# A change to a kernel

A Trainium2 kernel in raw Bass. Each change is traced through the code before it is run; then its result is given, and at the end why.

## The inputs

From the reference program:

~~~python
kernel_name = 'mk_xattn_ffn_d1_seqx_r4_6bf2ae'
~~~

The reference program's inputs, by name, type and shape:

~~~text
x: float32 [32, 256, 256]
fside_BxSxS_0: float32 [32, 256, 256]
ctx_1024: float32 [32, 256, 256]
mask_Bx16xSxS_bk1: bool [32, 16, 256, 256]
L0_xattn_Wq: float32 [1024, 256]
L0_xattn_bq: float32 [1024]
L0_xattn_Wk: float32 [1024, 256]
L0_xattn_bk: float32 [1024]
L0_xattn_Wgk: float32 [1024, 256]
L0_xattn_bgk: float32 [1024]
L0_xattn_Wv: float32 [1024, 256]
L0_xattn_bv: float32 [1024]
L0_xattn_Wgv: float32 [1024, 256]
L0_xattn_bgv: float32 [1024]
L0_xattn_Wo: float32 [256, 1024]
L0_xattn_bo: float32 [256]
L0_ffn_kernel: bfloat16 [256, 256]
L0_ffn_input_scale: float32 [1]
L0_ffn_kernel_scale: float32 [1]
L0_ffn_bias: bfloat16 [256]
~~~

## The kernel

This version passes the check below. Parts that the changes do not touch are left out, as marked.

~~~python
from contextlib import ExitStack
import concourse.bass as bass
from concourse import mybir
F32 = mybir.dt.float32
F32R = mybir.dt.float32r
BF16 = mybir.dt.bfloat16
FP8E5 = mybir.dt.float8e5
U8 = mybir.dt.uint8
U32 = mybir.dt.uint32
ALU = mybir.AluOpType
ACT = mybir.ActivationFunctionType
AX_X = mybir.AxisListType.X
P = 128
B, S, D, H = 32, 256, 256, 16
DK = 64
NK = 2 * S
QT = S // P
DT = D // P
KT = NK // P
GH = 4
NG = H // GH
GW = GH * DK
SCORE_SCALE = -1.0 / DK ** 0.5
LN_EPS = 1e-5
MASK_WEIGHT = 2.0 ** 116
E4_MAGIC = 1.5 * 2.0 ** 20
# ... lines 27 to 44 stand in the diff
    def kept(place, chunk):
# ... lines 46 to 52 stand in the diff
KV = ("k0", "k1", "v0", "v1")
K_KINDS = ("k0", "k1")
V_KINDS = ("v0", "v1")
ZQ = ("zt_next", "q")
assert (H - 1, "B") not in PLACES
def count_before(b, kinds):
    per = sum(kind in kinds for kind, _ in STEADY)
    head = sum(kind in kinds for kind, _ in PROLOGUE)
    if isinstance(b, int) and b == 0:
        return head
    return per * b + (head + sum(kind in kinds for kind, _ in FIRST) - per)
# ... lines 64 to 69 stand in the diff
        self.b, self.at = b, chunks_of(first, last)
        self.order = list(self.at)
    def before(self, place, kinds=ALL_KINDS):
        n = sum(self.at[p][0] in kinds for p in self.order[:self.order.index(place)])
        return count_before(self.b, kinds) + n
    def through(self, kind, group, kinds=ALL_KINDS):
        for p in self.order:
            if self.at[p] == (kind, group):
                return self.before(p, kinds) + 1
        raise KeyError(kind)
def xattn_ffn_kernel(nc, x, side_t, ctx_t, mask, wq_t, bq, wk_t, bk, wgk_t, bgk, wv_t, bv, wgv_t, bgv,
                     wo_t, bo, ffn_w, s_in, s_k, ffn_bias, out):
    with ExitStack() as ctx:
        def sb(name, shape, dt):
            return ctx.enter_context(nc.sbuf_tensor(name, shape, dt))
        def psum(name, shape, dt=F32):
            return ctx.enter_context(nc.psum_tensor(name, shape, dt))
        def sem(name):
            return ctx.enter_context(nc.semaphore(name))
        names = ["q", "k", "gk", "v", "gv"]
        w_hi = {n: sb(f"w{n}_hi", [P, DT, H * DK], F32R) for n in names}
        w_lo = {n: sb(f"w{n}_lo", [P, DT, H * DK], F32R) for n in names}
        wo_sb = sb("wo_sb", [P, H * DK // P, D], F32)
        ffn_q = sb("ffn_q", [P, DT, D], BF16)
        v_bias = sb("v_bias", [P, 2, H * DK], F32)
        qk_bias = sb("qk_bias", [P, 3, H * DK // P], F32)
# ... lines 96 to 98 left out
        ident = sb("ident", [P, P], F32)
        ident_bf = sb("ident_bf", [P, P], BF16)
        mask_weight = sb("mask_weight", [P, P], BF16)
        side_raw = sb("side_raw", [P, DT, S], F32)
        kv_hi = sb("kv_hi", [P, DT, NK], F32R)
        kv_lo = sb("kv_lo", [P, DT, NK], F32R)
        x_sb = sb("x_sb", [P, QT, D], F32)
        xbo = sb("xbo", [P, QT, D], F32)
        zt_hi = sb("zt_hi", [P, DT, S], F32R)
        zt_lo = sb("zt_lo", [P, DT, S], F32R)
        o_t = sb("o_t", [P, H // 2, S], F32)
# ... lines 110 to 116 left out
        stats = sb("stats", [P, 2, QT, 6], F32)
        mv = sb("mv", [P, 2, QT, 2], F32)
# ... lines 119 to 142 stand in the diff
        w_split = sem("w_split")
        w_hi_done = sem("w_hi_done")
        consts_loaded = sem("consts_loaded")
        wo_loaded = sem("wo_loaded")
        ident_zero = sem("ident_zero")
# ... lines 148 to 154 stand in the diff
        x_loaded = sem("x_loaded")
        out_stored = sem("out_stored")
        scores_done = sem("scores_done")
        pt_full = sem("pt_full")
        o_full = sem("o_full")
        misc_full = sem("misc_full")
# ... lines 161 to 168 stand in the diff
        pthi_done = sem("pthi_done")
        ptlo_done = sem("ptlo_done")
        olo_done = sem("olo_done")
        o_done = sem("o_done")
        min_done = sem("min_done")
        recip_done = sem("recip_done")
        norm_done = sem("norm_done")
# ... lines 176 to 191 left out
        f2_done = sem("f2_done")
        out_done = sem("out_done")
# ... lines 194 to 201 stand in the diff
        stage = {n: stages[i % len(stages)] for i, n in enumerate(names)}
        s_in_col, s_k_col, rs_in_col, rs_k_col, ss_col = (scales[:, i:i + 1] for i in range(5))
# ... lines 204 to 214 stand in the diff
            engine.wait_ge(semaphore, value)
            engine.sem_inc(waits_passed[name], 1)
        @block.sync
        def _(sp):
            def load_mask(b, n):
                if not (isinstance(b, int) and b == 0 and n < 2):
                    wait_apart(sp, "sp", scores_done, H * b + GH * (n - 1))
                src = one(mask, b).rearrange("o p n -> (o p) n")
                sp.dma_start(mask_sb[:, n % 2, :],
                             src[:, n * GH * QT * S:(n + 1) * GH * QT * S]).then_inc(mask_loaded[n % 2], 16)
            def one(ap, b):
                return ap[b:b + 1] if isinstance(b, int) else ap[bass.ds(b, 1)]
            def load_x(b):
                sp.dma_start(x_sb[:], one(x, b).rearrange("o (t p) d -> p (o t) d", p=P)).then_inc(x_loaded, 16)
            def load_side(b):
                sp.dma_start(side_raw[:],
                             one(side_t, b).rearrange("o (t p) k -> p (o t) k", p=P)).then_inc(side_loaded, 16)
            def load_ctx(b):
                sp.dma_start(scr_b[:].rearrange("p (t k) -> p t k", t=DT),
                             one(ctx_t, b).rearrange("o (t p) k -> p (o t) k", p=P)).then_inc(ctx_loaded, 16)
            def load_weight(n):
                before = names.index(n) - len(stages)
                if before >= 0:
                    sp.wait_ge(w_split, before + 1)
                sp.dma_start(stage[n].rearrange("p (t n) -> p t n", t=DT),
                             w_src[n].rearrange("(t p) n -> p t n", p=P)).then_inc(w_loaded[n], 16)
            def load_const(dst, src):
# ... lines 242 to 261 stand in the diff
            load_weight("k")
            load_weight("gk")
# ... lines 264 to 267 left out
            load_const(s_in_col, row(s_in, 1))
            load_const(s_k_col, row(s_k, 1))
            load_const(v_bias[:, 0, :], row(bv, H * DK))
            load_const(v_bias[:, 1, :], row(bgv, H * DK))
            load_mask(0, 0)
            load_const(bo_rows[:], row(bo, D))
            load_const(fb_rows[:], row(ffn_bias, D))
            load_const(xq[:].rearrange("p (t n) -> p t n", t=DT), ffn_w.rearrange("(t p) n -> p t n", p=P))
            load_mask(0, 1)
            load_weight("v")
# ... lines 278 to 291 stand in the diff
                            load_mask(b, 1)
                        if not last:
                            wait_apart(sp, "sp", kv_split, 2 * (b + 1))
# ... lines 295 to 297 left out
                    if h == 6 and not last:
                        wait_apart(sp, "sp", xbo_done, b + 1)
# ... lines 300 to 302 left out
                    if h == 8:
                        if not last:
                            if not first:
                                wait_apart(sp, "sp", xq_done, b)
                            load_ctx(b + 1)
                    if h == 15 and not first:
# ... lines 309 to 320 stand in the diff
            batch(B - 1, last=True)
            store(B - 1)
            sp.wait_ge(out_stored, 16 * B)
        @block.gpsimd
        def _(pool):
            nc.gpsimd.memset(minus_half[:], -0.5)
            nc.gpsimd.memset(ident[:], 0.0).then_inc(ident_zero, 1)
            pool.wait_ge(ident_zero, 1)
            nc.gpsimd.affine_select(out=ident[:], in_=ident[:], compare_op=ALU.not_equal, fill=1.0, base=0,
# ... lines 330 to 337 left out
            def split_rows(n, part):
                loaded = (side_loaded, ctx_loaded)[part]
                raw = (side_raw[:], scr_b[:].rearrange("p (t k) -> p t k", t=DT))[part]
                keys = slice(part * S, (part + 1) * S)
                wait_apart(pool, "pool", loaded, 16 * n)
                nc.gpsimd.tensor_scalar(kv_hi[:, :, keys], raw, 1.0, 0.0, ALU.mult, ALU.add).then_inc(kvhi_done, 1)
                pool.wait_ge(kvhi_done, 2 * (n - 1) + part + 1)
                nc.gpsimd.tensor_tensor(kv_lo[:, :, keys], raw, kv_hi[:, :, keys].bitcast(F32),
                                        ALU.subtract).then_inc(kv_split, 1)
            def copy_x(b):
                pool.wait_ge(z_done, QT * (b + 1))
# ... lines 349 to 375 stand in the diff
                nc.gpsimd.tensor_scalar(scr_a[:], z2[:], rs_in_col, 1.0, ALU.mult, ALU.mult).then_inc(v_done, 1)
            def finish(b, ff_freed):
                pool.wait_ge(misc_free, ff_freed)
                for t in range(QT):
                    nc.gpsimd.tensor_tensor(f1[:, t, :], f1[:, t, :], fb_rows[:], ALU.add).then_inc(f2_done, 1)
# ... lines 381 to 397 stand in the diff
                        pool.wait_ge(misc_full, c.through("v1", 3))
# ... lines 399 to 410 stand in the diff
                    if h == 14 and not first:
                        finish(b - 1, Chunks(b, first, last).through("ff_prev", 0))
                    if h == 10 and not last:
                        pool.wait_ge(misc_full, c.through("v0", 3))
                        split_rows(b + 2, 0)
            norm(0, 0)
# ... lines 417 to 424 left out
        def _(pe):
            mm = nc.tensor.matmul
            def split_product(dst, a_hi, a_lo, b_hi, b_lo):
                n = 0
                for t in range(DT):
                    for a, c in ((a_hi, b_hi), (a_lo, b_hi), (a_hi, b_lo)):
                        n += 1
                        last = mm(dst, a(t), c(t), start=(n == 1), stop=(n == 3 * DT))
                return last
            def chunk(c, place, first=False):
                kind, n = c.at[place]
                start = c.before(place)
                pe.wait_ge(misc_free, start)
                if kind == "q" and n == 0:
                    pe.wait_ge(zq_ready, c.before(place, ZQ))
# ... lines 440 to 442 left out
            def run_chunk(kind, n, b):
# ... lines 444 to 456 left out
                elif kind in ("v0", "v1"):
# ... lines 458 to 460 left out
                    for i in range(2):
                        keys = slice((2 * half + i) * P, (2 * half + i + 1) * P)
                        dst = ps_misc[:, i * GW:(i + 1) * GW]
                        last = split_product(dst, lambda t: kv_hi[:, t, keys], lambda t: kv_lo[:, t, keys],
                                             lambda t: w_hi[w][:, t, cols], lambda t: w_lo[w][:, t, cols])
                elif kind == "zt_next":
                    pe.wait_ge(z_done, QT * (b + 2))
                    last = transpose_z()
                elif kind in WO:
                    pe.wait_ge(wo_loaded, 16)
                    pe.wait_ge(o_done, H * b)
                    t = WO.index(kind)
                    for p in range(H // 2):
                        last = mm(ps_misc[:, t * D:(t + 1) * D], o_t[:, p, t * P:(t + 1) * P], wo_sb[:, p, :],
                                  start=(p == 0), stop=(p == H // 2 - 1))
                elif kind == "xq_prev":
                    pe.wait_ge(xq_done, b)
                    dst = ps_misc[:, 0:256].bitcast(BF16)
                    for t in range(DT):
                        for q in range(QT):
                            last = nc.tensor.transpose(dst[:, t * S + q * P:t * S + (q + 1) * P],
                                                       xq[:, q * D + t * P:q * D + (t + 1) * P], ident_bf[:])
                elif kind == "ff_prev":
                    for q in range(QT):
                        for t in range(DT):
                            last = mm(ps_misc[:, q * D:(q + 1) * D], xq_t[:, t, q * P:(q + 1) * P], ffn_q[:, t, :],
                                      start=(t == 0), stop=(t == DT - 1))
                return last
            def transpose_z():
                for t in range(DT):
                    for q in range(QT):
# ... lines 492 to 532 stand in the diff
            for j, (kind, n) in enumerate(PROLOGUE[1:]):
                pe.wait_ge(misc_free, j + 1)
                pe.wait_ge(w_split, {"q": 1, "k0": 3, "k1": 3, "v0": 4, "v1": 5}[kind])
                if kind == "q":
                    pe.wait_ge(zq_ready, 1)
                if kind == "k0":
                    pe.wait_ge(kv_split, 2)
# ... lines 540 to 547 stand in the diff
            scores(1, 1, free=False)
            def batch(b, first=False, last=False):
                c = Chunks(b, first, last)
                def do(place):
                    if place in c.at:
                        chunk(c, place)
                for h in range(H):
                    g = H * b + h
                    ahead = h + 2
                    if not (last and ahead >= H):
                        nxt = ahead // GH % NG
                        if ahead % GH == 0:
# ... lines 560 to 592 stand in the diff
                run_chunk(kind, 0, B).then_inc(misc_full, 1)
        @block.scalar
        def _(act):
            def copy_out(kind, n):
                if kind in KV:
                    dst = kv_out[:, KV_TURN.get((kind, n)), :]
                else:
                    dst = zq_out[:]
                if kind == "zt_next":
                    return nc.scalar.copy(dst, ps_misc[:])
                for j in range(2):
                    if kind == "q":
                        bias = qk_bias[:, 0, n * 2 + j:n * 2 + j + 1]
                    else:
                        p = n * 2 + int(kind[1])
                        bias = qk_bias[:, 1 + j, p:p + 1]
                    last = nc.scalar.activation(dst[:, j * S:(j + 1) * S], ps_misc[:, j * S:(j + 1) * S],
                                                ACT.Identity, bias=bias)
                return last
            def chunk(kind, n, before, kv_before, zq_before, b, early=False):
                if kind in V_KINDS:
                    return
                act.wait_ge(misc_full, before + 1)
                if kind in KV:
                    if not (early and kv_before < 2):
                        act.wait_ge(kv_ready, kv_before - 1)
                    copy_out(kind, n).then_inc(misc_free, 1)
                elif kind in ZQ:
# ... lines 621 to 623 left out
                elif kind == "xq_prev":
                    nc.scalar.copy(xq_t[:].rearrange("p t s -> p (t s)"),
                                   ps_misc[:, 0:256].bitcast(BF16)).then_inc(misc_free, 1)
                elif kind == "ff_prev":
                    nc.scalar.activation(f1[:].rearrange("p t d -> p (t d)"), ps_misc[:], ACT.Copy,
                                         scale=ss_col).then_inc(misc_free, 1)
            def zq_his(kind, n, before):
                act.wait_ge(misc_free, before + 1)
# ... lines 632 to 651 stand in the diff
                    act.wait_ge(o_done, g)
                nc.scalar.copy(o_lo[:], ps_o[DK:P, 0:S]).then_inc(olo_done, 1)
            def weight_hi(n):
                act.wait_ge(w_loaded[n], 16)
                nc.scalar.activation(w_hi[n][:].rearrange("p t n -> p (t n)"), stage[n], ACT.Copy,
                                     scale=W_SCALE.get(n, 1.0)).then_inc(w_hi_done, 1)
            hi_after = {"q": ("v",), "k0": ("gv",)}
            weight_hi("q")
            for j, (kind, n) in enumerate(PROLOGUE):
# ... lines 661 to 664 left out
                kv, zq = (sum(k in kinds for k, _ in PROLOGUE[:j]) for kinds in (KV, ZQ))
                chunk(kind, n, j, kv, zq, 0, early=True)
                if kind in ZQ:
                    zq_his(kind, n, j)
                for w in hi_after.get(kind, ()):
                    weight_hi(w)
            exps(0, 0, free=False)
            def batch(b, first=False, last=False):
                c = Chunks(b, first, last)
                def do(place):
                    if place in c.at:
                        chunk(*c.at[place], c.before(place), c.before(place, KV), c.before(place, ZQ), b)
                def his_of(place):
                    if c.at.get(place, ("",))[0] in ZQ:
                        zq_his(*c.at[place], c.before(place))
                for h in range(H):
                    g = H * b + h
                    if not (last and h == H - 1):
# ... lines 683 to 700 stand in the diff
                    chunk(kind, 0, TAIL_AT + j, 0, 0, B)
        @block.vector
        def _(dve):
            V = nc.vector
            def e4m3fn(v, t, dst, n, halves=(0, 1)):
# ... lines 706 to 709 left out
                if 0 in halves:
                    step(1, V.tensor_scalar(t.bitcast(U32), v.bitcast(U32), 0x7F800000, None, ALU.bitwise_and))
                    step(2, V.tensor_scalar(t, t, E4_MIN_NORMAL, E4_MAGIC, ALU.max, ALU.mult))
                    step(3, V.tensor_tensor(v, v, t, ALU.add))
                if 1 not in halves:
                    return None
                step(4, V.tensor_tensor(v, v, t, ALU.subtract))
                step(5, V.scalar_tensor_tensor(out=t, in0=v, scalar=E4_OVERFLOW, in1=v, op0=ALU.mult, op1=ALU.mult))
                return V.scalar_tensor_tensor(out=dst, in0=t, scalar=0.0, in1=v, op0=ALU.mult, op1=ALU.add)
            def zq_los(kind, n, before):
                dve.wait_ge(zq_hi_part, before + 1)
                for hi, lo, src in zq_parts(kind, n):
                    last = V.tensor_tensor(lo, src, hi.bitcast(F32), ALU.subtract)
                last.then_inc(zq_ready, 1)
            def moments(which, src, bn_ready, mv_ready, n):
                for t in range(QT):
                    V.bn_stats(stats[:, which, t, :], src[:, t, :]).then_inc(bn_ready, 1)
                for t in range(QT):
                    wait_apart(dve, "dve", bn_ready, QT * (n - 1) + t + 1)
                    V.bn_aggr(mv[:, which, t, :], stats[:, which, t, :]).then_inc(mv_ready, 1)
            def normalise(which, dst, src, done):
# ... lines 731 to 741 stand in the diff
            def chunk(kind, n, before, kv_before, b):
                if kind in V_KINDS:
                    copy_values(kind, n, before, kv_before)
                elif kind in WO:
                    t = WO.index(kind)
                    dve.wait_ge(misc_full, before + 1)
                    dve.wait_ge(xbo_done, b)
                    if t == 0 and not (isinstance(b, int) and b == 1):
                        dve.wait_ge(out_stored, 16 * (b - 1))
                    V.tensor_tensor(y[:, t, :], ps_misc[:, t * D:(t + 1) * D], xbo[:, t, :],
                                    ALU.add).then_inc(misc_free, 1)
# ... lines 753 to 769 stand in the diff
                e = h % 2
                dst = o_first[:] if h == 0 else o_t[e * DK:(e + 1) * DK, h // 2, :]
                V.tensor_tensor(dst, ps_o[0:DK, 0:S], o_lo[:],
                                ALU.add).then_inc(o_done, 1)
# ... lines 774 to 776 left out
            V.tensor_copy(ident_bf[:], ident[:])
            V.tensor_scalar(mask_weight[:], ident[:], MASK_WEIGHT, None, ALU.mult)
            dve.wait_ge(rstd_x, 1)
            normalise(1, scr_a, x_sb, z_done)
            def weight_lo(i):
                n = names[i]
                hi = w_hi[n][:].rearrange("p t n -> p (t n)")
                dve.wait_ge(w_hi_done, i + 1)
                V.scalar_tensor_tensor(out=w_lo[n][:].rearrange("p t n -> p (t n)"), in0=stage[n],
                                       scalar=W_SCALE.get(n, 1.0), in1=hi.bitcast(F32),
                                       op0=ALU.mult, op1=ALU.subtract).then_inc(w_split, 1)
            weight_lo(0)
            zq_los("zt_next", 0, 0)
            weight_lo(1)
            weight_lo(2)
            dve.wait_ge(consts_loaded, CONSTS)
# ... lines 793 to 802 stand in the diff
            mins(1, 1)
            recip(0, 0)
            def quantise_weights(half):
                v_w, t_w = scr_a[:], y[:].rearrange("p a b -> p (a b)")
                if half == 0:
                    dve.wait_ge(consts_done, 1)
                    V.tensor_scalar(v_w, xq[:], rs_k_col, None, ALU.mult).then_inc(prep_chain, 1)
                    dve.wait_ge(prep_chain, 1)
                e4m3fn(v_w, t_w, ffn_q[:].rearrange("p t n -> p (t n)"), 1, (half,))
            def quantise(b, half):
                if half == 0:
                    dve.wait_ge(v_done, b)
                last = e4m3fn(scr_a[:], scr_b[:], xq[:], b + 1, (half,))
                if half == 1:
                    last.then_inc(xq_done, 1)
# ... lines 818 to 820 left out
            def batch(b, first=False, last=False):
                c = Chunks(b, first, last)
                def do(place):
                    if place in c.at:
                        chunk(*c.at[place], c.before(place), c.before(place, KV), b)
                def los_of(place):
                    if c.at.get(place, ("",))[0] in ZQ:
                        zq_los(*c.at[place], c.before(place, ZQ))
                for h in range(H):
                    g = H * b + h
                    if not (last and h == H - 1):
                        recip((h + 1) % H, g + 1)
                    if not (last and h >= H - 2):
                        mins((h + 2) % H, g + 2)
                    do((h, "A"))
# ... lines 836 to 838 left out
                        normalise(1, scr_a, x_sb, z_done)
# ... lines 840 to 859 stand in the diff
            batch(0, first=True)
# ... lines 861 to 866 stand in the diff
            normalise_y(B)
            quantise(B, 0)
            quantise(B, 1)
def kernel(**inputs):
# ... lines 871 to 875 left out
    m = a["mask_Bx16xSxS_bk1"].reshape(B, H, QT, P, S).transpose(0, 3, 1, 2, 4).reshape(B, P, H * QT * S)
# ... lines 877 to 893 left out
    args.append(nc.dram_tensor("out_dram", (B, S, D), F32, kind="ExternalOutput").ap())
# ... lines 895 to 897 left out
~~~

## The check

Each version is built for the chip and then run in the instruction-level simulator with its race detector on. The run must end, and the outputs must be finite and agree with the reference within bounds. A version can fail by a data race, a semaphore race, a deadlock, NaN or inf, wrong values, a read of memory that it has not written, or a refusal by the build. The simulator fills memory that was never written with NaN and refuses most reads of bytes that still belong to an earlier tile.

## Change 1, to the kernel above

~~~diff
--- before.py
+++ after.py
@@ -27,18 +27,15 @@
 E4_MIN_NORMAL = 2.0 ** -6
 E4_OVERFLOW = 1.69e33
 PLACES = {
-    (0, "A"): ("k0", 1), (0, "B"): ("q", 1), (1, "A"): ("wo0_prev", 0), (1, "B"): ("k1", 1),
-    (2, "A"): ("wo1_prev", 0), (2, "B"): ("q", 2), (3, "A"): ("v0", 1), (3, "B"): ("k0", 2), (4, "A"): ("v1", 1),
-    (5, "A"): ("v0", 2), (5, "B"): ("k1", 2), (6, "A"): ("v1", 2), (6, "B"): ("q", 3), (7, "A"): ("k0", 3),
-    (7, "B"): ("xq_prev", 0), (8, "A"): ("k1", 3), (9, "A"): ("v0", 3), (9, "B"): ("v1", 3),
-    (10, "A"): ("zt_next", 0), (10, "B"): ("ff_prev", 0), (11, "B"): ("q", 0),
-    (12, "A"): ("k0", 0), (12, "B"): ("v0", 0), (13, "B"): ("k1", 0), (15, "A"): ("v1", 0),
+    (0, "A"): ("k0", 1), (0, "B"): ("q", 1), (1, "A"): ("k1", 1), (2, "A"): ("wo0_prev", 0), (2, "B"): ("v0", 1),
+    (3, "A"): ("wo1_prev", 0), (3, "B"): ("v1", 1), (4, "A"): ("q", 2), (4, "B"): ("k0", 2), (5, "A"): ("k1", 2),
+    (5, "B"): ("v0", 2), (6, "B"): ("v1", 2), (7, "A"): ("q", 3), (7, "B"): ("k0", 3), (8, "A"): ("k1", 3),
+    (8, "B"): ("xq_prev", 0), (9, "B"): ("v0", 3), (10, "A"): ("v1", 3), (10, "B"): ("zt_next", 0),
+    (11, "A"): ("ff_prev", 0), (11, "B"): ("q", 0), (12, "A"): ("k0", 0), (12, "B"): ("k1", 0), (13, "B"): ("v0", 0),
+    (14, "B"): ("v1", 0),
 }
-B_EARLY = (1, 2)
-assert all((h, "B") in PLACES and (h + 1, "A") in PLACES for h in B_EARLY)
-LAST_OWN = 10
 SLOT_ORDER = [(h, place) for h in range(H) for place in "AB"]
-PROLOGUE = [("zt_next", 0), ("q", 0), ("k0", 0), ("v0", 0), ("k1", 0), ("v1", 0)]
+PROLOGUE = [("zt_next", 0), ("q", 0), ("k0", 0), ("k1", 0), ("v0", 0), ("v1", 0)]
 WO = ("wo0_prev", "wo1_prev")
 PREV = WO + ("xq_prev", "ff_prev")
 def chunks_of(first, last):
@@ -46,7 +43,8 @@
         kind, group = chunk
         if first and kind in PREV:
             return False
-        return not (last and (kind == "zt_next" or place[0] > LAST_OWN))
+        own = kind in PREV or group > 0
+        return own or not last
     return {place: PLACES[place] for place in SLOT_ORDER if place in PLACES and kept(place, PLACES[place])}
 FIRST = list(chunks_of(True, False).values())
 STEADY = list(chunks_of(False, False).values())
@@ -64,6 +62,9 @@
 ALL_KINDS = KV + ZQ + PREV
 TAIL_AT = count_before(B - 1, ALL_KINDS) + len(chunks_of(False, True))
 TOTAL_CHUNKS = TAIL_AT + len(PREV)
+def pt_turn(pair, e):
+    return 0 if e == 0 else 1 + pair % 2
+KV_AFTER_K1 = len([k for k, _ in STEADY[STEADY.index(("k1", 0)) + 1:] if k in KV])
 KV_TURN = {chunk: i % 2 for i, chunk in enumerate(chunk for chunk in STEADY if chunk[0] in KV)}
 class Chunks:
     def __init__(self, b, first=False, last=False):
@@ -119,24 +120,24 @@
         var_eps = sb("var_eps", [P, 2, QT], F32)
         rstd = sb("rstd", [P, 2, QT], F32)
         minus_half = sb("minus_half", [P, QT], F32)
-        q_hh = sb("q_hh", [P, 2, GH, S], F32R)
-        q_lo = sb("q_lo", [P, 2, GH, S], F32R)
-        k_hl = sb("k_hl", [P, 2, GH, NK], F32R)
+        q_hi = sb("q_hi", [P, 2, GH // 2, S], F32R)
+        q_lo = sb("q_lo", [P, 2, GH // 2, S], F32R)
+        k_hi = sb("k_hi", [P, 2, GH // 2, NK], F32R)
+        k_lo = sb("k_lo", [P, 2, GH // 2, NK], F32R)
         v_hl = sb("v_hl", [P, 2, KT, GH, 2 * DK], F32R)
         mask_sb = sb("mask_sb", [P, 2, GH * QT * S], U8)
-        k_split = sb("k_split", [P, 2, NK], F32R)
         kv_out = sb("kv_out", [P, 2, 512], F32)
         zq_out = sb("zq_out", [P, 512], F32)
-        probs = sb("probs", [P, 2, QT, NK], F32)
-        pt_hi = sb("pt_hi", [P, 2, KT, S], F32R)
-        pt_lo = sb("pt_lo", [P, 2, KT, S], F32R)
-        neg_max = sb("neg_max", [P, 2, QT], F32)
-        sums = sb("sums", [P, 2, QT], F32)
-        recips = sb("recips", [P, 2, QT], F32)
+        probs = sb("probs", [P, 2, 2, NK], F32)
+        pt_hi = sb("pt_hi", [P, 3, KT, S], F32R)
+        pt_lo = sb("pt_lo", [P, 3, KT, S], F32R)
+        neg_max = sb("neg_max", [P, 2, 2], F32)
+        sums = sb("sums", [P, 2, 2], F32)
+        recips = sb("recips", [P, 2, 2], F32)
         o_lo = sb("o_lo", [DK, S], F32)
         o_first = sb("o_first", [DK, S], F32)
-        ps_scores = psum("ps_scores", [P, 2, QT, NK])
-        ps_pt = psum("ps_pt", [P, 2, 2, S])
+        ps_scores = psum("ps_scores", [P, 2, 2, NK])
+        ps_pt = psum("ps_pt", [P, 2, KT, P])
         ps_o = psum("ps_o", [P, 512])
         ps_misc = psum("ps_misc", [P, 512])
         w_loaded = {n: sem(f"w_loaded_{n}") for n in names}
@@ -148,7 +149,6 @@
         ident_done = sem("ident_done")
         consts_done = sem("consts_done")
         prep_chain = sem("prep_chain")
-        zeros_done = sem("zeros_done")
         mask_loaded = [sem("mask_loaded0"), sem("mask_loaded1")]
         side_loaded = sem("side_loaded")
         ctx_loaded = sem("ctx_loaded")
@@ -161,8 +161,6 @@
         misc_free = sem("misc_free")
         kv_hi_part = sem("kv_hi_part")
         kv_ready = sem("kv_ready")
-        k_placed = sem("k_placed")
-        q_placed = sem("q_placed")
         zq_hi_part = sem("zq_hi_part")
         zq_ready = sem("zq_ready")
         exp_done = sem("exp_done")
@@ -194,8 +192,6 @@
         CONSTS = 16 * 10
         W_SCALE = {"q": SCORE_SCALE}
         QUANT_STEPS = 5
-        K_PLACES = 16 * 4
-        Q_PLACES = 16 * 2
         w_src = {"q": wq_t, "k": wk_t, "gk": wgk_t, "v": wv_t, "gv": wgv_t}
         stages = [probs[:].rearrange("p a b c -> p (a b c)"), o_t[:].rearrange("p a b -> p (a b)"),
                   wo_sb[:].rearrange("p a b -> p (a b)")]
@@ -204,11 +200,8 @@
         def zq_parts(kind, n):
             if kind == "zt_next":
                 return [(zt_hi[:].rearrange("p t s -> p (t s)"), zt_lo[:].rearrange("p t s -> p (t s)"), zq_out[:])]
-            hh = q_hh[:, n % 2].rearrange("p (a e) s -> p e a s", e=2)
-            ql = q_lo[:, n % 2].rearrange("p (a e) s -> p e a s", e=2)
-            src = zq_out[:].rearrange("p (a s) -> p a s", s=S)
-            owns = [slice(e * DK, (e + 1) * DK) for e in range(2)]
-            return [(hh[own, e], ql[own, e], src[own]) for e, own in enumerate(owns)]
+            flat = "p a s -> p (a s)"
+            return [(q_hi[:, n % 2].rearrange(flat), q_lo[:, n % 2].rearrange(flat), zq_out[:])]
         block = ctx.enter_context(nc.Block())
         waits_passed = {e: sem(f"waits_passed_{e}") for e in ("sp", "pool", "dve")}
         def wait_apart(engine, name, semaphore, value):
@@ -242,20 +235,6 @@
                 sp.dma_start(dst, src).then_inc(consts_loaded, 16)
             def row(src, width):
                 return src.rearrange("(o n) -> o n", o=1).broadcast_to([P, width])
-            def place_keys(kind, n, kv_through):
-                for part, ready in enumerate((kv_hi_part, kv_ready)):
-                    wait_apart(sp, "sp", ready, kv_through)
-                    for e in range(2):
-                        own = slice(e * DK, (e + 1) * DK)
-                        to = slice((e ^ part) * DK, ((e ^ part) + 1) * DK)
-                        sp.dma_start(k_hl[to, n % 2, 2 * int(kind[1]) + e, :].bitcast(F32),
-                                     k_split[own, part, :].bitcast(F32)).then_inc(k_placed, 16)
-            def place_queries(n, zq_through):
-                wait_apart(sp, "sp", zq_hi_part, zq_through)
-                hh = q_hh[:, n % 2].rearrange("p (a e) s -> p e a s", e=2).bitcast(F32)
-                for e in range(2):
-                    own, other = slice(e * DK, (e + 1) * DK), slice((1 - e) * DK, (2 - e) * DK)
-                    sp.dma_start(hh[other, e], hh[own, e]).then_inc(q_placed, 16)
             load_x(0)
             load_weight("q")
             load_side(0)
@@ -278,14 +257,10 @@
             load_weight("gv")
             sp.wait_ge(w_split, len(stages))
             sp.dma_start(wo_sb[:], wo_t.rearrange("(t p) n -> p t n", p=P)).then_inc(wo_loaded, 16)
-            place_queries(0, 2)
-            place_keys("k0", 0, 1)
-            place_keys("k1", 0, 3)
             def store(b):
                 wait_apart(sp, "sp", out_done, b + 1)
                 sp.dma_start(one(out, b).rearrange("o (t p) d -> p (o t) d", p=P), y[:]).then_inc(out_stored, 16)
             def batch(b, first=False, last=False):
-                c = Chunks(b, first, last)
                 for h in range(H):
                     if h == 0:
                         if not first:
@@ -309,12 +284,6 @@
                         store(b - 1)
                     if h == 10 and not last:
                         load_mask(b + 1, 0)
-                    for place in ((h, "A"), (h, "B")):
-                        kind, n = c.at.get(place, ("", 0))
-                        if kind in K_KINDS:
-                            place_keys(kind, n, c.before(place, KV) + 1)
-                        if kind == "q":
-                            place_queries(n, c.before(place, ZQ) + 1)
             batch(0, first=True)
             with sp.Fori(1, B - 1) as b:
                 batch(b)
@@ -349,27 +318,25 @@
                 for t in range(QT):
                     i = nc.gpsimd.tensor_tensor(xbo[:, t, :], x_sb[:, t, :], bo_rows[:], ALU.add)
                 i.then_inc(xbo_done, 1)
-            def split_chunk(kind, n, copied, before, k_before):
+            def split_chunk(kind, n, copied, before):
                 src = kv_out[:, KV_TURN[kind, n], :]
                 r = n % 2
                 if kind in K_KINDS:
-                    hi, lo = k_split[:, 0, :], k_split[:, 1, :]
+                    hi, lo = k_hi[:, r, int(kind[1]), :], k_lo[:, r, int(kind[1]), :]
                 else:
                     half = int(kind[1])
                     v = v_hl[:, r, 2 * half:2 * half + 2, :, :].rearrange("p k h d -> p (k h) d")
                     src = src.rearrange("p (k d) -> p k d", d=DK)
                     hi, lo = v[:, :, 0:DK], v[:, :, DK:2 * DK]
                 wait_apart(pool, "pool", misc_free, copied)
-                if kind in K_KINDS and not (isinstance(k_before, int) and k_before == 0):
-                    wait_apart(pool, "pool", k_placed, K_PLACES * k_before)
                 nc.gpsimd.tensor_scalar(hi, src, 1.0, 0.0, ALU.mult, ALU.add).then_inc(kv_hi_part, 1)
                 pool.wait_ge(kv_hi_part, before + 1)
                 nc.gpsimd.tensor_tensor(lo, src, hi.bitcast(F32), ALU.subtract).then_inc(kv_ready, 1)
-            def norm(h, g):
+            def norm(u, g):
                 wait_apart(pool, "pool", recip_done, g + 1)
-                for t in range(QT):
-                    nc.gpsimd.tensor_scalar(probs[:, h % 2, t, :], probs[:, h % 2, t, :],
-                                            recips[:, h % 2, t:t + 1], 1.0,
+                for e in range(2):
+                    nc.gpsimd.tensor_scalar(probs[:, u % 2, e, :], probs[:, u % 2, e, :],
+                                            recips[:, u % 2, e:e + 1], 1.0,
                                             ALU.mult, ALU.mult).then_inc(norm_done, 1)
             def scale_quant_in(b):
                 wait_apart(pool, "pool", z2_done, QT * (b + 1))
@@ -381,17 +348,16 @@
                 pool.wait_ge(f2_done, QT * (b + 1))
                 nc.gpsimd.tensor_tensor(y[:], y[:], f1[:], ALU.add).then_inc(out_done, 1)
             rstd_of(1, mv_x, var_x, rstd_x, 1)
-            nc.gpsimd.memset(q_lo[:].rearrange("p a b c -> p (a b c)").bitcast(F32), 0.0).then_inc(zeros_done, 1)
             split_rows(1, 0)
             split_rows(1, 1)
             pool.wait_ge(consts_done, 1)
             for j, (kind, n) in enumerate(PROLOGUE[2:]):
-                split_chunk(kind, n, j + 3, j, sum(k in K_KINDS for k, _ in PROLOGUE[2:2 + j]))
+                split_chunk(kind, n, j + 3, j)
             def batch(b, first=False, last=False):
                 c = Chunks(b, first, last)
                 def split_at(place):
                     if c.at.get(place, ("",))[0] in KV:
-                        split_chunk(*c.at[place], c.before(place) + 1, c.before(place, KV), c.before(place, K_KINDS))
+                        split_chunk(*c.at[place], c.before(place) + 1, c.before(place, KV))
                 for h in range(H):
                     split_at((h - 1, "B"))
                     if h == 11 and not last:
@@ -399,12 +365,12 @@
                         split_rows(b + 2, 1)
                     if not (last and h == H - 1):
                         norm(h + 1, H * b + h + 1)
-                    if h == 3 and not first:
+                    if h == 4 and not first:
                         rstd_of(0, mv_y, var_y, rstd_y, b)
                     split_at((h, "A"))
                     if h == 5:
                         copy_x(b)
-                    if h == 4 and not first:
+                    if h == 5 and not first:
                         scale_quant_in(b - 1)
                     if h == 8 and not last:
                         rstd_of(1, mv_x, var_x, rstd_x, b + 2)
@@ -492,41 +458,42 @@
                         last = nc.tensor.transpose(ps_misc[:, t * S + q * P:t * S + (q + 1) * P],
                                                    scr_a[:, q * D + t * P:q * D + (t + 1) * P], ident[:])
                 return last
-            def scores(h, g, free=True):
+            def scores(u, g, free=True):
+                pair, t = u // 2, u % 2
+                r, a = pair // 2 % 2, pair % 2
+                rows = slice(t * P, (t + 1) * P)
+                if free:
+                    pe.wait_ge(exp_done, 2 * (g - 1))
+                for n, (q, k) in enumerate(((q_hi, k_hi), (q_lo, k_hi), (q_hi, k_lo))):
+                    for e in range(2):
+                        own = slice(e * DK, (e + 1) * DK)
+                        mm(ps_scores[:, u % 2, e, :], q[own, r, a, rows], k[own, r, a, :],
+                           start=(n == 0), stop=False)
+                for e in range(2):
+                    row = (2 * a + e) * QT + t
+                    m = mask_sb[:, r, row * S:(row + 1) * S].bitcast(FP8E5)
+                    last = mm(ps_scores[:, u % 2, e, 0:S], mask_weight[:], m, start=False, stop=True)
+                last.then_inc(scores_done, 1)
+            def transposes(u, g, first=False):
+                for e in range(2):
+                    pe.wait_ge(norm_done, 2 * g + e + 1)
+                    if not first:
+                        pe.wait_ge(ptlo_done, 2 * g - 1 + e)
+                    for kt in range(KT):
+                        last = nc.tensor.transpose(ps_pt[:, e, kt, :],
+                                                   probs[:, u % 2, e, kt * P:(kt + 1) * P], ident[:])
+                    last.then_inc(pt_full, 1)
+            def outputs(h, g, first=False):
+                pair, e = h // 2, h % 2
+                pe.wait_ge(ptlo_done, 2 * g + (2 if e else 3))
+                if not first:
+                    pe.wait_ge(o_done, g)
                 n, i = h // GH, h % GH
-                if free:
-                    pe.wait_ge(exp_done, QT * (g - 1))
-                for t in range(QT):
-                    dst = ps_scores[:, h % 2, t, :]
-                    rows = slice(t * P, (t + 1) * P)
-                    mm(dst, q_hh[:, n % 2, i, rows], k_hl[:, n % 2, i, :], start=True, stop=False)
-                    mm(dst, q_lo[:, n % 2, i, rows], k_hl[:, n % 2, i, :], start=False, stop=False)
-                    m = mask_sb[:, n % 2, (i * QT + t) * S:(i * QT + t + 1) * S].bitcast(FP8E5)
-                    last = mm(dst[:, 0:S], mask_weight[:], m, start=False, stop=True)
-                last.then_inc(scores_done, 1)
-            def transposes(h, g, first=False):
-                pe.wait_ge(norm_done, QT * (g + 1))
-                for k in range(2):
-                    if not first:
-                        pe.wait_ge(ptlo_done, 2 * g - 1 + k)
-                    for j in range(2):
-                        for t in range(QT):
-                            kt = 2 * k + j
-                            last = nc.tensor.transpose(ps_pt[:, k, j, t * P:(t + 1) * P],
-                                                       probs[:, h % 2, t, kt * P:(kt + 1) * P], ident[:])
-                    last.then_inc(pt_full, 1)
-            def outputs(h, g, first=False, tiles=range(KT)):
-                if 0 in tiles:
-                    pe.wait_ge(ptlo_done, 2 * (g + 1))
-                    if not first:
-                        pe.wait_ge(o_done, g)
-                n, i = h // GH, h % GH
-                for kt in tiles:
+                for kt in range(KT):
                     for pt in (pt_hi, pt_lo):
-                        last = mm(ps_o[:, 0:S], v_hl[:, n % 2, kt, i, :], pt[:, h % 2, kt, :],
+                        last = mm(ps_o[:, 0:S], v_hl[:, n % 2, kt, i, :], pt[:, pt_turn(pair, e), kt, :],
                                   start=(kt == 0 and pt is pt_hi), stop=(kt == KT - 1 and pt is pt_lo))
-                if KT - 1 in tiles:
-                    last.then_inc(o_full, 1)
+                last.then_inc(o_full, 1)
             pe.wait_ge(ident_done, 1)
             pe.wait_ge(z_done, QT)
             transpose_z().then_inc(misc_full, 1)
@@ -540,8 +507,6 @@
                 run_chunk(kind, n, 0).then_inc(misc_full, 1)
             pe.wait_ge(zq_ready, 2)
             pe.wait_ge(kv_ready, 4)
-            pe.wait_ge(k_placed, K_PLACES * 2)
-            pe.wait_ge(q_placed, Q_PLACES)
             pe.wait_ge(mask_loaded[0], 16)
             pe.wait_ge(consts_done, 1)
             scores(0, 0, free=False)
@@ -560,33 +525,26 @@
                             bb = b + ahead // H
                             pe.wait_ge(mask_loaded[nxt % 2], 16 * (2 * bb + nxt // 2 + 1))
                             pe.wait_ge(zq_ready, c.through("q", nxt, ZQ))
-                            pe.wait_ge(q_placed, Q_PLACES * c.through("q", nxt, ("q",)))
-                            pe.wait_ge(k_placed, K_PLACES * c.through("k0", nxt, K_KINDS))
-                        if ahead % GH == 2:
-                            if ahead == 2:
-                                if not first:
-                                    pe.wait_ge(k_placed, K_PLACES * count_before(b, K_KINDS))
-                            else:
-                                pe.wait_ge(k_placed, K_PLACES * c.through("k1", nxt, K_KINDS))
+                            pe.wait_ge(kv_ready, c.through("k0", nxt, KV))
+                        if ahead == 2 and not first:
+                            pe.wait_ge(kv_ready, count_before(b, KV) - KV_AFTER_K1)
+                        if ahead % GH == 2 and ahead > 2:
+                            pe.wait_ge(kv_ready, c.through("k1", nxt, KV))
                         scores(ahead % H, g + 2)
                     do((h, "A"))
+                    if not (first and h < 2):
+                        if h == 2 and not first:
+                            pe.wait_ge(kv_ready, count_before(b, KV))
+                        if h > 2 and (h - 2) % GH == 0:
+                            pe.wait_ge(kv_ready, c.through("v1", (h - 2) // GH, KV))
+                        outputs((h - 2) % H, g - 2, first and h == 2)
                     transposes(h, g, first and h == 0)
-                    if not (first and h == 0):
-                        if (h - 1) % GH == 0:
-                            n = (h - 1) // GH
-                            if n > 0:
-                                pe.wait_ge(kv_ready, c.through("v1", n, KV))
-                        outputs((h - 1) % H, g - 1, first and h == 1, range(KT - 1))
-                    if h in B_EARLY:
-                        do((h, "B"))
-                    if not (first and h == 0):
-                        outputs((h - 1) % H, g - 1, tiles=[KT - 1])
-                    if h not in B_EARLY:
-                        do((h, "B"))
+                    do((h, "B"))
             batch(0, first=True)
             with pe.Fori(1, B - 1) as b:
                 batch(b)
             batch(B - 1, last=True)
+            outputs(H - 2, H * B - 2)
             outputs(H - 1, H * B - 1)
             for j, kind in enumerate(PREV):
                 pe.wait_ge(misc_free, TAIL_AT + j)
@@ -632,20 +590,22 @@
                 for hi, _, src in zq_parts(kind, n):
                     last = nc.scalar.copy(hi, src)
                 last.then_inc(zq_hi_part, 1)
-            def exps(h, g, free=True):
+            def exps(u, g, free=True):
                 act.wait_ge(min_done, g + 1)
                 if free:
                     act.wait_ge(pt_full, 2 * (g - 1))
-                for t in range(QT):
-                    nc.scalar.activation(probs[:, h % 2, t, :], ps_scores[:, h % 2, t, :], ACT.Exp,
-                                         bias=neg_max[:, h % 2, t:t + 1], scale=-1.0,
-                                         accum_out=sums[:, h % 2, t:t + 1]).then_inc(exp_done, 1)
-            def pt_his(h, g, free=True):
-                for k in range(2):
-                    act.wait_ge(pt_full, 2 * g + k + 1)
-                    if free and k == 0:
+                for e in range(2):
+                    nc.scalar.activation(probs[:, u % 2, e, :], ps_scores[:, u % 2, e, :], ACT.Exp,
+                                         bias=neg_max[:, u % 2, e:e + 1], scale=-1.0,
+                                         accum_out=sums[:, u % 2, e:e + 1]).then_inc(exp_done, 1)
+            def pt_his(u, g, free=True):
+                pair, t = u // 2, u % 2
+                for e in range(2):
+                    act.wait_ge(pt_full, 2 * g + e + 1)
+                    if free and t == 0 and e == 0:
                         act.wait_ge(o_full, g - 1)
-                    nc.scalar.copy(pt_hi[:, h % 2, 2 * k:2 * k + 2, :], ps_pt[:, k, :, :]).then_inc(pthi_done, 1)
+                    nc.scalar.copy(pt_hi[:, pt_turn(pair, e), :, t * P:(t + 1) * P],
+                                   ps_pt[:, e, :, :]).then_inc(pthi_done, 1)
             def o_los(g, first=False):
                 act.wait_ge(o_full, g + 1)
                 if not first:
@@ -683,18 +643,16 @@
                         exps((h + 1) % H, g + 1, free=not (first and h == 0))
                     his_of((h - 1, "B"))
                     do((h, "A"))
+                    if not (first and h < 2):
+                        o_los(g - 2, first and h == 2)
                     pt_his(h, g, free=not (first and h < 2))
-                    if h in B_EARLY:
-                        do((h, "B"))
-                    if not (first and h == 0):
-                        o_los(g - 1, first and h == 1)
-                    if h not in B_EARLY:
-                        do((h, "B"))
+                    do((h, "B"))
                     his_of((h, "A"))
             batch(0, first=True)
             with act.Fori(1, B - 1) as b:
                 batch(b)
             batch(B - 1, last=True)
+            o_los(H * B - 2)
             o_los(H * B - 1)
             for j, kind in enumerate(PREV):
                 if kind not in WO:
@@ -731,11 +689,10 @@
                 for t in range(QT):
                     V.tensor_scalar(dst[:, t * D:(t + 1) * D], src[:, t, :], mv[:, which, t, 0:1],
                                     rstd[:, which, t:t + 1], ALU.subtract, ALU.mult).then_inc(done, 1)
-            def copy_values(kind, n, before, kv_before, kv_wait=True):
+            def copy_values(kind, n, before, kv_before):
                 cols = slice(n * GW, (n + 1) * GW)
                 dve.wait_ge(misc_full, before + 1)
-                if kv_wait:
-                    dve.wait_ge(kv_ready, kv_before - 1)
+                dve.wait_ge(kv_ready, kv_before - 1)
                 bias = v_bias[:, int(kind[1]):int(kind[1]) + 1, cols].broadcast_to([P, 2, GW])
                 V.tensor_tensor(kv_out[:, KV_TURN[kind, n], :].rearrange("p (k c) -> p k c", c=GW),
                                 ps_misc[:].rearrange("p (k c) -> p k c", c=GW), bias, ALU.add).then_inc(misc_free, 1)
@@ -753,17 +710,19 @@
                     if t == QT - 1:
                         dve.wait_ge(misc_free, before + 1)
                         moments(0, y, bn_y, mv_y, b)
-            def mins(h, g):
+            def mins(u, g):
                 dve.wait_ge(scores_done, g + 1)
-                V.tensor_reduce(neg_max[:, h % 2, :], ps_scores[:, h % 2, :, :], AX_X, ALU.min).then_inc(min_done, 1)
-            def recip(h, g):
-                dve.wait_ge(exp_done, QT * (g + 1))
-                V.reciprocal(recips[:, h % 2, :], sums[:, h % 2, :]).then_inc(recip_done, 1)
-            def pt_los(h, g):
-                for k in range(2):
-                    dve.wait_ge(pthi_done, 2 * g + k + 1)
-                    V.tensor_tensor(pt_lo[:, h % 2, 2 * k:2 * k + 2, :], ps_pt[:, k, :, :],
-                                    pt_hi[:, h % 2, 2 * k:2 * k + 2, :].bitcast(F32),
+                V.tensor_reduce(neg_max[:, u % 2, :], ps_scores[:, u % 2, :, :], AX_X, ALU.min).then_inc(min_done, 1)
+            def recip(u, g):
+                dve.wait_ge(exp_done, 2 * (g + 1))
+                V.reciprocal(recips[:, u % 2, :], sums[:, u % 2, :]).then_inc(recip_done, 1)
+            def pt_los(u, g):
+                pair, t = u // 2, u % 2
+                q = slice(t * P, (t + 1) * P)
+                for e in range(2):
+                    dve.wait_ge(pthi_done, 2 * g + e + 1)
+                    V.tensor_tensor(pt_lo[:, pt_turn(pair, e), :, q], ps_pt[:, e, :, :],
+                                    pt_hi[:, pt_turn(pair, e), :, q].bitcast(F32),
                                     ALU.subtract).then_inc(ptlo_done, 1)
             def o_adds(h, g):
                 dve.wait_ge(olo_done, g + 1)
@@ -793,10 +752,9 @@
             V.tensor_scalar(qk_bias[:, 0, :], qk_bias[:, 0, :], SCORE_SCALE, None, ALU.mult)
             V.reciprocal(scales[:, 2:4], scales[:, 0:2])
             V.tensor_tensor(ss_col, s_in_col, s_k_col, ALU.mult).then_inc(consts_done, 1)
-            dve.wait_ge(zeros_done, 1)
             zq_los("q", 0, 1)
             weight_lo(3)
-            copy_values("v0", 0, 3, 1, kv_wait=False)
+            copy_values("v0", 0, 4, 2)
             weight_lo(4)
             copy_values("v1", 0, 5, 3)
             mins(0, 0)
@@ -840,20 +798,17 @@
                     if h == 3:
                         dve.wait_ge(o_done, g - 2)
                         V.tensor_copy(o_t[0:DK, 0, :], o_first[:])
+                    if not (first and h < 2):
+                        o_adds((h - 2) % H, g - 2)
                     pt_los(h, g)
-                    if h in B_EARLY:
-                        do((h, "B"))
-                    if not (first and h == 0):
-                        o_adds((h - 1) % H, g - 1)
-                    if h not in B_EARLY:
-                        do((h, "B"))
+                    do((h, "B"))
                     los_of((h, "A"))
-                    if h == 3 and not first:
+                    if h == 4 and not first:
                         normalise_y(b)
                     if h in (4, 5) and first:
                         quantise_weights(h - 4)
-                    if h in (5, 6) and not first:
-                        quantise(b, h - 5)
+                    if h in (6, 7) and not first:
+                        quantise(b, h - 6)
                     if h == 7 and not last:
                         dve.wait_ge(x_loaded, 16 * (b + 2))
                         moments(1, x_sb, bn_x, mv_x, b + 2)
@@ -861,6 +816,7 @@
             with dve.Fori(1, B - 1) as b:
                 batch(b)
             batch(B - 1, last=True)
+            o_adds(H - 2, H * B - 2)
             o_adds(H - 1, H * B - 1)
             for t, kind in enumerate(WO):
                 chunk(kind, 0, TAIL_AT + t, 0, B)
~~~

### Trace

1. Hunks in diff order.
- PLACES, PROLOGUE and `chunks_of`: new chunk schedule; B_EARLY and LAST_OWN go.
- `pt_turn` and `KV_AFTER_K1` are added.
- Buffers: q_hi/q_lo and k_hi/k_lo replace q_hh/q_lo/k_hl/k_split; probs is [.,2,2,NK]; pt_hi/pt_lo have three slots; ps_pt is [P,2,KT,P].
- zeros_done, k_placed, q_placed and the placing DMAs go; `zq_parts` is flat.
- Pool: `split_chunk` and `norm` are rewritten; `rstd_of`, `scale_quant_in` move one trip later.
- PE: `scores` and `transposes` work on units u=(pair,t); `outputs` works by head and trails by two trips.
- ACT and DVE: exps, pt_his, mins, recip and pt_los follow units; o_los/o_adds trail by two; normalise_y moves to 4 and quantise to 6,7.

2. Space. q/k went from 8+8+16+4=36 KiB to 4+4+8+8=24; pt from 16 to 24. The net is −4 KiB. PSUM: ps_scores has 4 banks, ps_pt 2×4×128×4=4 KiB (2), ps_o 1, ps_misc 1, which makes 8.

3. Score meaning and banks. Unit u=5: pair 2, t=1, r=1, a=0. `q[own, r, a, rows]` against `k[own, r, a, :]`, both at partitions 0 or 64. The q chunk lays pair j at block j, head e at e*64; chunk k0/k1 holds pair n*2+a with all 512 keys. The indices agree, and the mask row is (2a+e)*QT+t. The products are hi·hi, lo·hi and hi·lo, all that is needed. Do the two row tiles share a bank? `ps_scores[:, u % 2, e, :]` is 2 KiB per e, so the halves write different banks; the Trainium skill's PSUM page forbids only concurrent row tiles in one bank. Each bank gets one start=True, at n==0, and its additions follow.

4. Scores reuse. `exp_done >= 2*(g-1)` covers unit g−2, which used the same pair of banks. mins waits scores_done g+1, exps waits min_done g+1. At trip h, scores(h+2) needs exps(h), issued by ACT in trip h−1. probs: exps g waits pt_full 2(g−1), the transposes of g−2, which waited for its norm and recip; so sums and recips are covered too.

5. Transposes. norm increments per e, and `norm_done >= 2g+e+1` matches. `ptlo_done >= 2g-1+e` is unit g−1, half e, so ps_pt bank e has been read by ACT and then DVE. No two engines meet in one bank.

6. Outputs counts. Head g even (e=0) needs units g and g+1, half 0: 2(g+1)+1=2g+3. Odd head: unit g half 1 gives 2g+2. Both match the code. At trip 2, outputs(0) needs pt_los(1) from trip 1. Trips 0 and 1 of batch b do heads 14 and 15 of b−1; the tail does the last two. `o_done >= g` frees ps_o.

7. Can pt slot 0 be overwritten early? Pair p, t=0, e=0 waits `o_full >= g-1`, thus head g−2, the even head of pair p−1. The second half, t=1, comes later on ACT. Slots 1+pair%2 were last read by head g−3, before head g−2 on PE. Pair 7 uses slot 2 and pair 0 slot 1, so the wrap is sound. pt_lo follows pthi_done.

8. Operand rings. A k, q or v buffer is rewritten only after its chunk's misc_full, and the tensor-engine page says matmuls complete in program order; so readers must be issued before the chunk. k0 2 at (4,B): units 0–1 were scored in trips before 0. q 2 at (4,A): unit 3 was scored in trip 1. q 0 at (11,B): unit 11 in trip 9. k1 1 at (1,A): previous unit 15 in trip 13. v0 2 at (5,B): head 3 is output in trip 5, before `do((h, "B"))`. v0 3 at (9,B): head 7 likewise; v0 0 at (13,B): head 11 likewise; v0 1 at (2,B): head 15 in trip 1. The v cases are tight, yet each order holds.

9. Are operands ready? Group n≥1 waits zq_ready and kv_ready through k0 when ahead=4n, and k1 when ahead=4n+2. For ahead==2 the count is minus KV_AFTER_K1=2 (v0 0, v1 0 follow k1 0), right. V waits: trip 2 for the whole count, trips 6, 10, 14 for v1 1, 2, 3 at (3,B), (6,B), (10,A). Pool splits those in trips 4, 7 and 10, in time. In the first batch `kv_ready >= 4` precedes scores(0).

10. kv_out turns. Order k0,k1,v0,v1 in every group gives 0,1,0,1, also in PROLOGUE. The writer waits kv_before−1, i.e. the chunk two back. `copy_values("v0", 0, 4, 2)`: misc_full 5, kv_ready 1, right; v1's call has the arguments 5 and 3. Prologue on ACT: gv's weight_hi comes after k0 and needs w_split 2 for its load; v0 on PE needs w_split 4, made by weight_lo(3) after ACT's v. No cycle. The ACT lines at 661–664 are left out.

11. WO and o_t. wo0 at (2,A) waits o_done 16b, given by o_adds(15) in trip 1. o_adds(0) goes to o_first in trip 2. The copy into o_t in trip 3 waits `g - 2`=16b+1 and comes after `do((3, "A"))`, whose misc_full proves wo1 read o_t. o_adds(1) comes after that. This closes the overwrite.

12. Moved tail of the previous batch. wo1's moments on DVE are in trip 3, rstd_of on Pool in 4, normalise_y at the end of DVE 4, scale_quant_in at the end of Pool 5, quantise in 6 and 7, xq_prev at (8,B), ff_prev at (11,A), finish in 14. copy_x in trip 5 overwrites xbo only after rstd_of has waited for mv_y, after both WO reads. SP's load_ctx waits xq_done b. normalise into scr_a comes after quantise in DVE order and waits rstd_x, whose rstd_of waited for mv_x of the moments issued after quantise; and zt_next at (10,B) precedes q 0 at (11,B). Where `los_of((h-1, "B"))` stands is in left-out lines; q used B places before.

13. kv_hi rewriting: Pool trip 10 waits through v0 3 (9,B), trip 11 through v1 3 (10,A); k0 3 and k1 3 precede both. The kv_split wait for k0 0 lies in left-out lines; k0 remains the first group-0 KV chunk.

14. Removed waits: k_placed, q_placed and zeros_done lose both waits and increments. Halves of q_hi/q_lo are fully written now, so no zeros are needed. In the last batch `own` drops group 0 and zt_next; TAIL_AT uses the same list, and h+2≥16 is skipped.

15. Weighing: no fault is found. The riskiest access is v0 2's overwrite of v_hl ring 0 at (5,B), closed by `outputs((h - 2) % H, ...)` standing ahead of `do((h, "B"))`. What remains is the left-out lines and the 64-row fp32r tiles. The forecast is a pass.

Verdict before the run: it passes the check (chance of passing: 84 in 100).

### Result

The version passed the check. It also gave the right result on a Trainium2 chip.

## Why change 1 passed

A near version failed with a data race:

~~~text
RaceCondition: Single-core race (core 0)
WRITE(kv_out) without proper synchronization with prior op READ(kv_out) which is Pool instruction #16, but this WRITE is only synchronized with Pool instructions through #14.
Prior Instruction I-201 :  PL TensorTensor wait:S[kv_hi_part]>=1 out=[dt.float32r@k_lo_set:[[2048, 128], [1, 512]]] in=[dt.float32@kv_out_set:[[1024, 128], [1, 512]], dt.float32@k_hi_set:[[2048, 128], [1, 512]]] op=AluOpType.subtract  update:S[kv_ready]++1
[cut]
~~~

From that version to this one:

~~~diff
--- before.py
+++ after.py
@@ -36,5 +36,5 @@
 }
 SLOT_ORDER = [(h, place) for h in range(H) for place in "AB"]
-PROLOGUE = [("zt_next", 0), ("q", 0), ("k0", 0), ("v0", 0), ("k1", 0), ("v1", 0)]
+PROLOGUE = [("zt_next", 0), ("q", 0), ("k0", 0), ("k1", 0), ("v0", 0), ("v1", 0)]
 WO = ("wo0_prev", "wo1_prev")
 PREV = WO + ("xq_prev", "ff_prev")
@@ -690,9 +690,8 @@
                     V.tensor_scalar(dst[:, t * D:(t + 1) * D], src[:, t, :], mv[:, which, t, 0:1],
                                     rstd[:, which, t:t + 1], ALU.subtract, ALU.mult).then_inc(done, 1)
-            def copy_values(kind, n, before, kv_before, kv_wait=True):
+            def copy_values(kind, n, before, kv_before):
                 cols = slice(n * GW, (n + 1) * GW)
                 dve.wait_ge(misc_full, before + 1)
-                if kv_wait:
-                    dve.wait_ge(kv_ready, kv_before - 1)
+                dve.wait_ge(kv_ready, kv_before - 1)
                 bias = v_bias[:, int(kind[1]):int(kind[1]) + 1, cols].broadcast_to([P, 2, GW])
                 V.tensor_tensor(kv_out[:, KV_TURN[kind, n], :].rearrange("p (k c) -> p k c", c=GW),
@@ -756,5 +755,5 @@
             zq_los("q", 0, 1)
             weight_lo(3)
-            copy_values("v0", 0, 3, 1, kv_wait=False)
+            copy_values("v0", 0, 4, 2)
             weight_lo(4)
             copy_values("v1", 0, 5, 3)
~~~

`kv_out` has two slots, and `KV_TURN` takes its turns from STEADY, where every group now runs k0, k1, v0, v1: turns 0, 1, 0, 1. With these waits the prologue's chunks must alternate between the slots too, because a V copy is protected by `dve.wait_ge(kv_ready, kv_before - 1)`, which covers the chunk two back.

The near version kept k0, v0, k1, v1. There k0 and v0 both used slot 0 back to back, and `copy_values("v0", 0, 3, 1, kv_wait=False)` skipped the wait. The message names the reader, I-201: it waits `kv_hi_part` >= 1 and writes `k_lo`, so it is the subtract of k0's split. It does not name the writer; that is likely the v0 copy on the Vector engine. k1 used slot 1.

In this version k0 and k1 fill slots 0 and 1 unwaited, then `copy_values("v0", 0, 4, 2)` waits `kv_ready` >= 1, which that same subtract increments; v1 waits for 2.

The unwaited call stood in the earlier passing kernel too. There STEADY's old order gave k0 0 turn 0 and v0 0 turn 1, so the slots differed. The deciding rule, that a write must be ordered after the last read of its slot, comes from the message; the turns come from the code. The near version on a chip: not run.

The trace in hindsight. The forecast was right. Step 10 decided it: turns 0, 1, 0, 1 "also in PROLOGUE", and misc_full 5, kv_ready 1 for v0. It left out that k0 and k1 skip the wait through `if not (early and kv_before < 2)`, which is harmless since they take different slots.



Step 12 rested on unprinted lines without saying so: the trip of `normalise(1, scr_a, x_sb, z_done)` is not shown, nor is the body of `rstd_of`. It flagged only `los_of`; step 13 flagged its unseen `kv_split` wait. The simulator pass settles these, and the 64-row tiles of step 15, for the checker; the chip's right result is one separate observation.

To carry over. When a schedule change alters an order from which buffer turns are derived, recompute the turn of every prologue chunk, and check that each copy's wait, or its permitted lack of one, still covers the last reader of that slot.
